# A change to a kernel

A Trainium2 kernel in raw Bass for eight cores. Each change is traced through the code before it is run; then its result is given, and at the end why.

## The inputs

From the reference program:

~~~python
kernel_name = 'mk_xattn_ffn_d4_seqx_r8_1b7636'
~~~

The reference program's inputs, by name, type and shape, before any split over the cores:

~~~text
x: float32 [8, 128, 128]
ctx_1024: float32 [8, 128, 128]
L0_xattn_in_proj_w: float32 [384, 128]
L0_xattn_in_proj_b: float32 [384]
L0_xattn_out_w: float32 [128, 128]
L0_xattn_out_b: float32 [128]
L0_ffn_ln_gamma: float32 [128]
L0_ffn_ln_beta: float32 [128]
L0_ffn_abel_w: float32 [128, 128]
L0_ffn_abel_b: float32 [128]
L0_ffn_moe_gate_w: float32 [128, 8]
L0_ffn_moe_gate_b: float32 [8]
L0_ffn_ew1: float32 [8, 128, 256]
L0_ffn_eb1: float32 [8, 256]
L0_ffn_ew2: float32 [8, 256, 128]
L0_ffn_eb2: float32 [8, 128]
L0_ffn_gens: float32 [3, 128, 128]
L0_ffn_gc_w: float32 [256, 1]
L0_ffn_gc_b: float32 [1]
L1_xattn_Wq: float32 [128, 128]
L1_xattn_bq: float32 [128]
L1_xattn_Wk: float32 [128, 128]
L1_xattn_bk: float32 [128]
L1_xattn_Wv: float32 [128, 128]
L1_xattn_bv: float32 [128]
L1_xattn_Wo: float32 [128, 128]
L1_xattn_bo: float32 [128]
L1_xattn_w1: float32 [64, 3]
L1_xattn_b1: float32 [64]
L1_xattn_w2: float32 [64, 64]
L1_xattn_b2: float32 [64]
L1_xattn_w3: float32 [1, 64]
L1_xattn_b3: float32 [1]
L1_ffn_w1: float32 [8, 512, 128]
L1_ffn_w2: float32 [8, 128, 256]
L1_ffn_router_w: float32 [8, 128]
L2_xattn_Wq: float32 [128, 128]
L2_xattn_Wk: float32 [128, 128]
L2_xattn_Wv: float32 [128, 128]
L2_xattn_Wo: float32 [128, 128]
L2_ffn_w_gate: float32 [512, 128]
L2_ffn_w_up: float32 [512, 128]
L2_ffn_w_down: float32 [128, 512]
L3_xattn_Wq: float32 [128, 512]
L3_xattn_Wkv: float32 [128, 1024]
L3_xattn_null_kv: float32 [2, 64]
L3_xattn_ln_q_g: float32 [512]
L3_xattn_ln_q_b: float32 [512]
L3_xattn_ln_out_g: float32 [512]
L3_xattn_ln_out_b: float32 [512]
L3_xattn_Wout: float32 [512, 128]
L3_ffn_gate_w: float32 [128, 8]
L3_ffn_gate_b: float32 [8]
L3_ffn_w1: float32 [8, 128, 512]
L3_ffn_b1: float32 [8, 512]
L3_ffn_w2: float32 [8, 512, 128]
L3_ffn_b2: float32 [8, 128]
~~~

## The kernel

This version passes the check below. Parts that the changes do not touch are left out, as marked.

~~~python
import concourse.bass as bass
from concourse import mybir
from contextlib import ExitStack
CORES = 8
T, D = 128, 128
NH, HD = 16, 8
GR, HG = 4, 4
E = 8
EPS = 1e-5
NEG = -1.0e30
LOG_T_MIN, LOG_T_MAX = -2.302585092994046, 2.302585092994046
LN2 = 0.6931471805599453
# ... lines 13 to 15 left out
BLOCKS = INNER // 128
# ... lines 17 to 24 left out
PARAM_COLS = dict(
    l0_wq=128, l0_wk=128, l0_wv=128, l0_bq=1, l0_bk=1, l0_bv=1,
# ... lines 27 to 35 left out
MOE_W = [(256, 256, 2), (512, 256, 0), (512, 512, 4)]
EXPERTS_PER_LOAD = 2
def places(cols):
    at, out = 0, {}
    for name, width in cols.items():
        out[name] = (at, width)
        at += width
    return out, at
CONST_AT, CONST_N = places(CONST_COLS)
# ... lines 45 to 51 stand in the diff
    ctx = ExitStack()
    with ctx:
        def sb(name, shape, dt=fp32):
            return ctx.enter_context(nc.sbuf_tensor(name, shape, dt))
        def sem(name):
            return ctx.enter_context(nc.semaphore(name))
        x = sb("x", [T, D])
        ctxT = sb("ctxT", [D, T])
        consts = sb("consts", [128, CONST_N])
# ... lines 61 to 73 left out
        gen, gen2, lift, mid, high, scaled, pw = [early[:, k].rearrange("p (a g n) -> p a g n", a=2, g=3) for k in range(7)]
# ... lines 75 to 79 left out
        def par(name, lo=0, n=None):
            at, width = PARAM_AT[name]
            return params[:, at + lo:at + (width if n is None else lo + n)]
        def row(name, lo=0, n=None):
            at, width = ROW_AT[name]
            return rows[:, at + lo:at + (width if n is None else lo + n)]
# ... lines 86 to 88 left out
        causk = sb("causk", [128, T], bf16)
        ones = sb("ones", [128, 128])
        negln2 = sb("negln2", [128, 1])
        bn = sb("bn", [T, 6])
        mv = sb("mv", [T, 8, 2])
        veps = sb("veps", [T, 9])
        rstd = sb("rstd", [T, 9])
        neghalf = sb("neghalf", [128, 1])
        xn = sb("xn", [T, 8, D])
# ... lines 98 to 107 stand in the diff
        Vz = sb("Vz", [T, NH * 128 + 128])
        def head_columns(half, first):
            at = half * 8 * 128 + first
            return Vz[:, at:at + 8 * (128 + HD)].rearrange("p (h s) -> p h s", s=128 + HD)[:, :, 0:HD]
        negmb = sb("negmb", [T, 3, NH], bf16)
        Ex = sb("Ex", [T, NH * T])
        rinv = sb("rinv", [D, T])
        oT = sb("oT", [D, 3, T])
# ... lines 116 to 128 left out
        ix = sb("ix", [T, 3, 8], u32)
# ... lines 130 to 159 left out
        hgate, hh, hr = [late[:, INNER * k:INNER * (k + 1)] for k in range(3)]
        hq = sb("hq", [T, 512], bf16)
        hqT = sb("hqT", [128, 512], bf16)
        km = sb("km", [128, 5, BLOCKS])
        blocks = lambda a: a.rearrange("p (j n) -> p j n", j=BLOCKS)
        qe, o3, qs, qeT, EkT, Ek, Bd = [late[:, INNER * k:INNER * (k + 1)] for k in range(3, 10)]
        qeT, EkT, Bd = blocks(qeT), blocks(EkT), blocks(Bd)
        nullpart = blocks(late[:, 10 * INNER:10 * INNER + BLOCKS * LD])
# ... lines 168 to 174 stand in the diff
        mv3 = sb("mv3", [T, 2, 2])
        rs3 = sb("rs3", [T, 2])
        ve3 = sb("ve3", [T, 3])
        qh = sb("qh", [T, 3, LH])
        bank = [ctx.enter_context(nc.psum_tensor(f"bank{i}", [128, 512], fp32)) for i in range(8)]
        xnT_at, q_at, oT_at, lg_at = slice(0, 128), slice(128, 256), slice(256, 384), slice(384, 384 + E)
        x_loaded, ctx_loaded, consts_loaded, masks_loaded, gens_loaded, rows_loaded, stored = [sem(n) for n in (
            "x_loaded", "ctx_loaded", "consts_loaded", "masks_loaded", "gens_loaded", "rows_loaded", "stored")]
        params_loaded = [sem(f"params_loaded{i}") for i in range(len(LOADS))]
        moe_loaded = [[sem(f"moe{m}_loaded{i}") for i in range(E // EXPERTS_PER_LOAD)] for m in range(3)]
        ones_made, vz_made, caus_made, bd_made, ident_made, gamma_made, gwo_made = [sem(n) for n in (
            "ones_made", "vz_made", "caus_made", "bd_made", "ident_made", "gamma_made", "gwo_made")]
        dchain, pchain = sem("dchain"), sem("pchain")
# ... lines 188 to 197 stand in the diff
            "gen_ps", "gen2_ready", "lift_ready", "mid_ready", "pw_ready", "sq_ps", "sq_ready")]
        turn_ready = sem("turn_ready")
        high_summed, low_summed = sem("high_summed"), sem("low_summed")
        head_exp_ready, rstd_ps, rstd_row_ready, q_scaled = [sem(n) for n in (
            "head_exp_ready", "rstd_ps", "rstd_row_ready", "q_scaled")]
        centred_ready, late_ready = sem("centred_ready"), sem("late_ready")
        wgt_ready, wT_ps, wT_ready, bias_ps = [sem(n) for n in ("wgt_ready", "wT_ps", "wT_ready", "bias_ps")]
        acc_done = [sem(f"acc_done{m}") for m in range(3)]
        veps_ready, rstd_ready, ve3_ready, rs3_ready, neghalf_made = [sem(n) for n in (
            "veps_ready", "rstd_ready", "ve3_ready", "rs3_ready", "neghalf_made")]
        lg_ps, gap_ready, gap_done = sem("lg_ps"), sem("gap_ready"), sem("gap_done")
        up_ps, h_ready, down_ps = [[sem(f"{n}{m}") for m in range(3)]
                                               for n in ("up_ps", "h_ready", "down_ps")]
        abel_ps, abel_ready, xres_ready, y_ready, yT_ps, yT_ready, r_ps, gz_ready, tanh_ready = [sem(n) for n in (
            "abel_ps", "abel_ready", "xres_ready", "y_ready", "yT_ps", "yT_ready", "r_ps", "gz_ready",
            "tanh_ready")]
        wabs_ready, wtot_ps, wsc_ready, wq_ready = [sem(n) for n in ("wabs_ready", "wtot_ps", "wsc_ready", "wq_ready")]
        xq_ready, xqT_ps, xqT_ready, asc_ready, gu_ps, gate_ready, hq_ready, hqT_ps, hqT_ready, dn_ps = [sem(n) for n in (
            "xq_ready", "xqT_ps", "xqT_ready", "asc_ready", "gu_ps", "gate_ready", "hq_ready", "hqT_ps", "hqT_ready", "dn_ps")]
        kT3_ps, kmax_ready, ekT_ready, ek_ps, ek_ready, v3_ps, v3_ready, ctx_ps, bd_ready, null_ready, null_made = [
            sem(n) for n in ("kT3_ps", "kmax_ready", "ekT_ready", "ek_ps", "ek_ready", "v3_ps", "v3_ready", "ctx_ps",
                             "bd_ready", "null_ready", "null_made")]
        lno_ps, lno_ready, q3_ps, qs_ready, qe_ready, qeT_ps, qeT_ready, o3_ps, o3_ready, o3T_ps, o3T_ready, y3_ps = [sem(n) for n in (
            "lno_ps", "lno_ready", "q3_ps", "qs_ready", "qe_ready", "qeT_ps", "qeT_ready", "o3_ps", "o3_ready", "o3T_ps", "o3T_ready", "y3_ps")]
        block = ctx.enter_context(nc.Block())
        HALVES = [slice(0, INNER // 2), slice(INNER // 2, INNER)]
        HEAD_HALVES = [slice(0, LH // 2), slice(LH // 2, LH)]
# ... lines 225 to 227 left out
        idt6 = ident.unsqueeze(1).broadcast_to([128, 6, 128])
        def flat(a):
            return a.rearrange("p a g n -> p (a g) n")
        TURN = {0: 1, 1: 2, 2: 3, 3: 4, 4: 5, 6: 6, 7: 7}
        CHUNKS = [w2 // 128 for _, w2, _ in MOE_W]
        S_BANKS = [[0, 1, 2, 5], [0, 1, 2, 3], [0, 1, 2, 3]]
        UP_RING = [[0, 1], [0, 1, 5, 3], [0, 1, 2, 3]]
        DOWN_BANKS = [[2, 3, 2, 3, 2, 3, 2, 7], [6, 7, 2], [6, 7]]
        up_at = lambda m, e: bank[UP_RING[m][e % len(UP_RING[m])]]
        down_at = lambda m, e: bank[DOWN_BANKS[m][e % len(DOWN_BANKS[m])]][:, 0:D]
        AV_BANKS = [[2, 5], [5, 3], [1, 2]]
# ... lines 239 to 245 stand in the diff
        LATE = 6
        @block.sync
        def _(sp):
            def load_params(n):
                first, last = LOADS[n]
                lo, hi = PARAM_AT[first][0], sum(PARAM_AT[last])
                sp.dma_start(params[:, lo:hi], params_in[:, lo:hi]).then_inc(params_loaded[n], 16)
            def load_experts(m):
                for i in range(E // EXPERTS_PER_LOAD):
                    e = slice(EXPERTS_PER_LOAD * i, EXPERTS_PER_LOAD * (i + 1))
                    place, to = experts_of([moe0, moe1, moe2][m], m), e
                    if m == 2 and i >= E // EXPERTS_PER_LOAD // 2:
                        sp.wait_ge(down_ps[0], E)
                        place, to = experts_of(moe0, 2), slice(e.start - E // 2, e.stop - E // 2)
# ... lines 260 to 265 left out
            sp.dma_start(gen, gens_in).then_inc(gens_loaded, 16)
# ... lines 267 to 280 left out
        def _(pool):
# ... lines 282 to 298 left out
                nc.gpsimd.memset(head_columns(half, 64 * (1 - half)), 1.0).then_inc(vz_made, 1)
            def value_columns(K):
                pool.wait_ge(v_ready, K + 1)
                if K:
                    pool.wait_ge(av_done, 2 * K)
                for half in range(2):
                    last = nc.gpsimd.tensor_copy(head_columns(half, 64 * half),
                                                 V[:, K, 64 * half:64 * half + 64].rearrange("p (h d) -> p h d", d=HD))
# ... lines 307 to 313 stand in the diff
            def weight_quant(k):
                w = par(("l2_wg", "l2_wu", "l2_wd")[k])
                link(nc.gpsimd.tensor_scalar(wr[:, 0], w, wsc[:, 1, k:k + 1], MAGIC, ALU.mult, ALU.add))
                link(nc.gpsimd.tensor_scalar(wr[:, 1], wr[:, 0], MAGIC, 1.0, ALU.subtract, ALU.min))
                nc.gpsimd.tensor_scalar(wq[:, k, :], wr[:, 1], -1.0, None, ALU.max).then_inc(wq_ready, 1)
                pool.wait_ge(wq_ready, k + 1)
            pool.wait_ge(neghalf_made, 1)
            deviation(0)
            pool.wait_ge(consts_loaded, 16)
            pool.wait_ge(gens_loaded, 16)
            link(nc.gpsimd.tensor_scalar(flat(scaled), flat(gen), X5 / X4 * SCALED, 0.0, ALU.mult, ALU.add))
# ... lines 325 to 329 left out
            nc.gpsimd.tensor_scalar(flat(scaled), flat(gen), SCALED, 0.0, ALU.mult, ALU.add).then_inc(high_summed, 1)
# ... lines 331 to 335 left out
            nc.gpsimd.tensor_scalar(gammac[:], par("ln_gamma"), (1.0 + EPS) ** -0.5, None, ALU.mult).then_inc(gamma_made, 1)
# ... lines 337 to 343 left out
            pool.wait_ge(abel_ready, 1)
            nc.gpsimd.tensor_scalar(abel[:, 1], abel[:, 0], 0.5, None, ALU.mult).then_inc(xres_ready, 1)
            pool.wait_ge(xres_ready, 1)
            nc.gpsimd.tensor_tensor(xres[:, 2], xres[:, 1], abel[:, 1], ALU.add).then_inc(xres_ready, 1)
            pool.wait_ge(masks_loaded, 16)
            nc.gpsimd.tensor_copy(causq[:], const("causal_q"))
            nc.gpsimd.tensor_copy(causk[:], const("causal_k")).then_inc(caus_made, 1)
            head_keys(1)
# ... lines 352 to 359 stand in the diff
            deviation(3)
# ... lines 361 to 367 stand in the diff
            deviation(5)
            weight_quant(2)
            pool.wait_ge(params_loaded[5], 16)
            nc.gpsimd.tensor_tensor(gwo, par("l3_wo").rearrange("p (j d) -> p j d", j=BLOCKS),
                                    par("lno_g").unsqueeze(2).broadcast_to([128, BLOCKS, D]), ALU.mult).then_inc(gwo_made, 1)
            deviation3(0)
            deviation3(1)
            deviation(7)
        @block.scalar
        def _(act):
            copy = lambda dst, src: nc.scalar.activation(dst, src, ACT.Copy)
            def norm_turned(n):
                act.wait_ge(xnT_ps, TURN[n])
                src = bank[4][:, xnT_at]
                if n in (3, 7):
                    copy(rstd_row[:], src).then_inc(centred_ready, 1)
                else:
                    copy(xnT[:, n], src).then_inc(xnT_ready, 1)
            def keys_values(K, ps):
# ... lines 387 to 391 left out
                if K == 2:
                    copy(kT[:, K], bank[ps][:, 0:128]).then_inc(k_ready, 1)
                elif K == 1:
                    nc.scalar.activation(kT[:, K], bank[ps][:, 0:128], ACT.Identity, bias=par(f"l{K}_bk"),
                                         accum_out=ksum[:]).then_inc(k_ready, 1)
                else:
                    nc.scalar.activation(kT[:, K], bank[ps][:, 0:128], ACT.Identity, bias=par(f"l{K}_bk")).then_inc(k_ready, 1)
                if K:
                    values_copied(K, ps)
            def values_copied(K, ps):
                copy(V[:, K], bank[ps][:, 128:256]).then_inc(v_ready, 1)
            def attention(K):
# ... lines 404 to 407 left out
                src = bank[4][:, q_at]
                if K:
                    act.wait_ge(rstd_ps, RSTD_ROWS[2 * K])
                    copy(rstd_row[:], bank[RSTD_BANKS[2 * K]][:, 0:T]).then_inc(rstd_row_ready, 1)
                else:
                    act.wait_ge(q_ps, 1)
                if K == 1:
                    keys_values(2, 3)
                    act.wait_ge(q_scaled, 1)
                    nc.scalar.activation(qT[:, 0], qscaled[:], ACT.Identity, bias=par("l1_bq"),
                                         accum_out=qsum[:]).then_inc(q_ready, 1)
                    linear_keys()
                    for r in range(GR):
                        act.wait_ge(nms_ready, r + 1)
                        for h in range(HG * r, HG * (r + 1)):
                            if h == NH - 2:
                                last.then_inc(stat_half, 1)
                            last = nc.scalar.activation(Ein[:, T * h:T * (h + 1)],
                                                        bank[S_BANKS[1][r]][:, T * (h % HG):T * (h % HG + 1)],
                                                        ACT.Exp, scale=HG_SCALE, bias=nms[:, h:h + 1],
# ... lines 428 to 430 left out
                    for k in range(2):
                        act.wait_ge(mlp_ps, k + 1)
                        nc.scalar.activation(tmlp[:, k, :], bank[4][0:64, NH * k:NH * (k + 1)], ACT.Gelu,
                                             bias=par(f"t_b{k + 1}")[0:64]).then_inc(mlp_ready, 1)
# ... lines 435 to 437 left out
                    act.wait_ge(st_ps, GR + 1)
                    nc.scalar.activation(tinv[:], logt[:], ACT.Exp, scale=-1.0, bias=negln2[:]).then_inc(tinv_ready, 1)
                    act.wait_ge(tinv_ready, 1)
                    for h in range(HG):
                        nc.scalar.activation(Ex[:, T * h:T * (h + 1)], bank[ST_BANKS[1][0]][:, T * h:T * (h + 1)], ACT.Exp,
                                             scale=tinv[:, h:h + 1]).then_inc(head_exp_ready, 1)
                    for r in range(1, GR):
                        cols = slice(HG * T * r, HG * T * (r + 1))
                        act.wait_ge(ein_ready, r)
# ... lines 447 to 457 stand in the diff
                            copy(gen2[:, a], bank[6 + a][:, 0:384].rearrange("p (g n) -> p g n", g=3)).then_inc(gen2_ready, 1)
                    for r in range(GR):
                        act.wait_ge(st_ps, GR * K + r + 1)
                        if K and r == 0:
                            act.wait_ge(av_done, 2 * K)
                        nc.scalar.activation(Ex[:, HG * T * r:HG * T * (r + 1)], bank[ST_BANKS[K][r]][:], ACT.Exp,
                                             scale=HG_SCALE).then_inc(exp_ready, 1)
                    if K == 0:
                        act.preload_act_table(ACT.Gelu)
            def squared_half(k, a):
                act.wait_ge(sq_ps, 2 * k + a + 1)
                return copy(pws[(k + 1) % 2][:, a], bank[6 + a][:, 0:384].rearrange("p (g n) -> p g n", g=3))
            def linear_keys():
                act.wait_ge(kmax_ready, 3)
                for j in range(BLOCKS):
                    nc.scalar.activation(EkT[:, j], bank[6][:, T * j:T * (j + 1)], ACT.Exp, bias=km[:, 1, j:j + 1],
                                         accum_out=km[:, 2, j:j + 1])
                nc.scalar.activation(km[:, 3], km[:, 0], ACT.Exp).then_inc(ekT_ready, 1)
            def experts(m):
                if m:
                    norm_turned([1, 3, 7][m])
                def router():
                    act.wait_ge(gap_ready, m + 1)
                    if m == 1:
                        nc.scalar.activation(pr[:], lg[:, 1], ACT.Exp, bias=sm[:, 1, 0:1],
# ... lines 483 to 489 left out
                for e in range(E):
                    if m != 1 and e == 3:
                        act.wait_ge(wT_ps, 1 if m == 0 else 2)
                        if m == 0:
                            copy(late_wgt[:], bank[4][:, 0:2 * T])
                        copy(wT[:], bank[4][0:E, oT_at]).then_inc(wT_ready, 1)
                    src = up_at(m, e)
# ... lines 497 to 499 left out
                    if m == 1:
                        nc.scalar.activation(hg[:, e % RING], src[:, 0:256], ACT.Tanh, scale=0.5).then_inc(tanh_gate, 1)
                    else:
                        bias_at = sum(MOE_W[m][:2])
                        for c in range(CHUNKS[m]):
                            last = nc.scalar.activation(hs[:, e % RING, 128 * c:128 * (c + 1)], src[:, 128 * c:128 * (c + 1)],
                                                        ACT.Gelu, bias=expert(m, e)[:, bias_at + c:bias_at + c + 1])
# ... lines 507 to 513 left out
                    if m == 1 and 2 <= e < 5:
                        act.wait_ge(params_loaded[4], 16)
                        nc.scalar.activation([qs, qe, o3][e - 2], par(("l2_wg", "l2_wu", "l2_wd")[e - 2]), ACT.Abs,
                                             accum_out=wabs[:, e - 2:e - 1]).then_inc(wabs_ready, 1)
                if m == 0:
                    act.wait_ge(yT_ps, 1)
                    copy(yT[:], bank[4][:, xnT_at]).then_inc(yT_ready, 1)
# ... lines 521 to 530 left out
            def linear_attention():
                norm_turned(6)
                act.wait_ge(lno_ps, 1)
                copy(lno, bank[6][:, 0:256].rearrange("p (k n) -> p k n", k=2)).then_inc(lno_ready, 1)
# ... lines 535 to 537 left out
                for i, c in enumerate(HALVES):
                    act.wait_ge(qeT_ps, i + 1)
                    copy(qeT.rearrange("p j t -> p (j t)")[:, c], bank[QET_BANKS[i]][:, c]).then_inc(qeT_ready, 1)
                for i, c in enumerate(HALVES):
                    act.wait_ge(o3T_ps, i + 1)
                    copy(o3T.rearrange("p j t -> p (j t)")[:, c], bank[O3T_BANKS[i]][:, c]).then_inc(o3T_ready, 1)
# ... lines 544 to 551 left out
            copy(V3, bank[7][:]).then_inc(v3_ready, 1)
# ... lines 553 to 559 left out
        def _(dve):
# ... lines 561 to 569 left out
            mask = const("mask4").unsqueeze(2).broadcast_to([128, HG, T])
            def layer_norm(n):
                src = out_of(n // 2) if n in (1, 3, 5) else x[:]
                link(nc.vector.bn_stats(bn[:], src))
# ... lines 574 to 584 left out
                if n in (2, 3, 4, 5, 7):
                    nc.vector.tensor_scalar(xn[:, n], src, mv[:, n, 0:1], None, ALU.subtract).then_inc(xn_ready, 1)
                    if n == 3:
                        residual(1)
                    if n in (3, 7):
                        dve.wait_ge(rstd_ps, RSTD_ROWS[n])
                        dve.wait_ge(centred_ready, 1 if n == 3 else 2)
                        nc.vector.tensor_tensor(xnT[:, n], rstd_row[:], bank[RSTD_BANKS[n]][:, 0:T],
                                                ALU.mult).then_inc(xnT_ready, 1)
                    return
# ... lines 595 to 606 stand in the diff
                nc.vector.scalar_tensor_tensor(flat(lift), flat(gen), X1 / (X2 * SCALED), flat(gen2), ALU.mult,
                                               ALU.add).then_inc(lift_ready, 1)
            def halves(ps):
                return [(a, bank[ps + a][:, 0:384].rearrange("p (g n) -> p g n", g=3)) for a in range(2)]
            def series_eighth():
                dve.wait_ge(gen_ps, 3)
                dve.wait_ge(high_summed, 1)
                for a, fourth in halves(6):
                    nc.vector.scalar_tensor_tensor(mid[:, a], gen2[:, a], X3 * SCALED ** 2 / FOURTH, fourth, ALU.mult, ALU.add)
                    last = nc.vector.scalar_tensor_tensor(high[:, a], fourth, X7 / X4 * FOURTH, high[:, a], ALU.mult, ALU.add)
                last.then_inc(mid_ready, 1)
            def series_sum(a):
                dve.wait_ge(gen_ps, 4 + a)
# ... lines 620 to 635 left out
            def rotation_step(k):
                dve.wait_ge(sq_ps, 2 * SQUARINGS + k)
                nc.vector.tensor_copy([rot23, rot][k][:, 0:D], bank[6][:, 0:128]).then_inc(sq_ready, 1)
                if k == 1:
                    dve.wait_ge(sq_ready, SQUARINGS + 2)
                    nc.vector.scalar_tensor_tensor(gjunk[:, 1], rot[:, 0:D], 1.0, par("gc_m"), ALU.mult, ALU.mult,
                                                   accum_out=rot[:, D:D + 1]).then_inc(sq_ready, 1)
            def attention(K):
                layer_norm(2 * K)
                if K == 0:
# ... lines 646 to 653 stand in the diff
                        nc.vector.tensor_copy(xnT[:, 2], bank[4][:, xnT_at]).then_inc(xnT_ready, 1)
                        linear_key_maxima()
                    dve.wait_ge(rstd_row_ready, K)
                    dve.wait_ge(q_ps, K + 1)
                    scaled_queries = lambda dst: nc.vector.tensor_tensor(dst, bank[4][:, q_at], rstd_row[:], ALU.mult)
                    if K == 1:
# ... lines 660 to 667 stand in the diff
                else:
                    for r in range(GR):
                        dve.wait_ge(s_ps, GR * K + r + 1)
                        nc.vector.tensor_reduce(negmb[:, K, HG * r:HG * (r + 1)],
                                                bank[S_BANKS[K][r]][:].rearrange("p (s t) -> p s t", s=HG), AX.X, ALU.max,
                                                negate=True).then_inc(max_ready, 1)
                if K == 0:
                    series_fourth()
                for half in range(2):
                    dve.wait_ge(av_done, 2 * K + half + 1)
                    mine, other = slice(64 * half, 64 * half + 64), slice(64 - 64 * half, 128 - 64 * half)
# ... lines 679 to 682 left out
                last.then_inc(oT_ready, 1)
                if K == 0:
                    series_sum(0)
                dve.wait_ge(out_ps, K + 1)
            def residual(K):
                sums[0] += 1
                nc.vector.tensor_copy(x[:], out_of(K)).then_inc(x_ready, 1)
            def link_x(ins):
                sums[0] += 1
                ins.then_inc(x_ready, 1)
                dve.wait_ge(x_ready, sums[0])
            sums = [0]
# ... lines 695 to 701 stand in the diff
                    for h in range(first, end):
                        e = Ein[:, T * h:T * (h + 1)]
# ... lines 704 to 710 stand in the diff
                def maxima_of(heads, scores):
                    link(nc.vector.tensor_reduce(negF[:, heads], scores.rearrange("p (s t) -> p s t", t=T), AX.X, ALU.max,
                                                 negate=True))
                    return nc.vector.tensor_scalar(nms[:, heads], negF[:, heads], HG_SCALE, None, ALU.mult)
                def maxima(r):
                    dve.wait_ge(s_ps, GR + r + 1)
                    maxima_of(slice(HG * r, HG * (r + 1)), bank[S_BANKS[1][r]][:]).then_inc(nms_ready, 1)
                maxima(0)
                maxima(1)
                maxima(2)
                squares(0, HG)
                maxima(3)
                squares(HG, 2 * HG)
                squares(2 * HG, 3 * HG)
                nc.vector.tensor_copy(negmb[:, 1], negF[:]).then_inc(max_ready, GR)
                nc.vector.tensor_scalar(F[:, 1], negF[:], -HG_SCALE / T, None, ALU.mult)
                squares(NH - HG, NH - 2)
                dve.wait_ge(stat_ready, GR)
# ... lines 729 to 743 left out
                for r in range(1, GR):
                    dve.wait_ge(st_ps, GR + r + 1)
                    nc.vector.tensor_tensor(Ein[:, HG * T * r:HG * T * (r + 1)].rearrange("p (s t) -> p s t", s=HG),
                                            bank[ST_BANKS[1][r]][:].rearrange("p (s t) -> p s t", s=HG),
                                            tinv[:, HG * r:HG * (r + 1)].unsqueeze(2).broadcast_to([128, HG, T]),
# ... lines 749 to 755 left out
            def linear_key_shift():
                dve.wait_ge(kmax_ready, 1)
                link(nc.vector.tensor_tensor(km[:, 0], km[:, 0], par("null_k"), ALU.max))
                nc.vector.tensor_scalar(km[:, 1], km[:, 0], -1.0, None, ALU.mult).then_inc(kmax_ready, 1)
                dve.wait_ge(kmax_ready, 2)
                nc.vector.tensor_tensor(km[:, 0], par("null_k"), km[:, 1], ALU.add).then_inc(kmax_ready, 1)
# ... lines 762 to 766 left out
            def linear_context():
# ... lines 768 to 770 left out
                for s in range(2):
                    rr = slice(64 * s, 64 * s + 64)
                    last = nc.vector.tensor_tensor(Bs[rr], bank[6][rr].rearrange("p (j e) -> p j e", j=BLOCKS)[:, :, rr],
                                                   nullpart[rr], ALU.add)
                link(last)
                for s in range(2):
                    rr = slice(64 * s, 64 * s + 64)
                    last = nc.vector.tensor_tensor(Bd[rr, :, rr], Bs[rr],
                                                   km[rr, 4].unsqueeze(2).broadcast_to([64, BLOCKS, LD]), ALU.mult)
                last.then_inc(bd_ready, 1)
            def experts(m):
                layer_norm([1, 3, 7][m])
                if m == 0:
                    dve.wait_ge(xnT_ps, TURN[1])
                    dve.wait_ge(gamma_made, 1)
                    nc.vector.tensor_scalar(xnT[:, 1], bank[4][:, xnT_at], gammac[:], par("ln_beta"), ALU.mult,
# ... lines 787 to 797 left out
                if m == 0:
                    dve.wait_ge(abel_ready, 1)
                    link(nc.vector.scalar_tensor_tensor(gjunk[:, 0], abel[:, 0], 1.0, par("gc_a"), ALU.mult, ALU.mult,
                                                        accum_out=gz[:, 0:1]))
                    nc.vector.tensor_scalar(gz[:, 1:2], gz[:, 0:1], par("gc_b"), 0.5, ALU.add, ALU.mult).then_inc(gz_ready, 1)
# ... lines 803 to 852 left out
            def gated_first(t):
                src = up_at(1, t)
                dve.wait_ge(tanh_gate, t + 1)
                if t >= RING:
                    dve.wait_ge(down_ps[1], t - RING + 1)
                gates[t] = signal(nc.vector.scalar_tensor_tensor(hg[:, t % RING], hg[:, t % RING], 1.0, src[:, 0:256], ALU.add,
# ... lines 859 to 864 left out
            def gate_scores(m):
                dve.wait_ge(lg_ps, m + 1)
                src = bank[4][:, lg_at]
                s = sm[:, m]
                if m == 1:
                    link(nc.vector.tensor_copy(lg[:, 1], src))
                    nc.vector.tensor_reduce(s[:, 0:1], lg[:, 1], AX.X, ALU.max, negate=True).then_inc(gap_ready, 1)
                else:
                    link(nc.vector.tensor_tensor(lg[:, m], src, par("l0_gate_b" if m == 0 else "l3_gate_b"), ALU.add))
# ... lines 874 to 948 left out
            def linear_attention():
# ... lines 950 to 958 left out
                for i, c in enumerate(HALVES):
                    last = nc.vector.scalar_tensor_tensor(qg[:, 0, c], bank[i][:, c], mv3[:, 0, 0:1], par("lnq_g")[:, c],
# ... lines 961 to 963 left out
                normed = [signal(nc.vector.scalar_tensor_tensor(qg[:, 1, c], qg[:, 0, c], rs3[:, 0:1], par("lnq_b")[:, c], ALU.mult,
# ... lines 965 to 969 left out
                for i, h in enumerate(HEAD_HALVES):
                    dve.wait_ge(dchain, topped[i])
                    nc.vector.tensor_tensor(heads(qs)[:, h], heads(qg[:, 1])[:, h],
                                            qh[:, 0, h].unsqueeze(2).broadcast_to([T, LH // 2, LD]),
# ... lines 974 to 977 left out
                for i, h in enumerate(HEAD_HALVES):
                    dve.wait_ge(o3_ps, i + 1)
                    nc.vector.tensor_tensor(heads(o3)[:, h], heads(bank[O3_BANKS[i]][:])[:, h],
                                            qh[:, 2, h].unsqueeze(2).broadcast_to([T, LH // 2, LD]), ALU.mult).then_inc(o3_ready, 1)
# ... lines 982 to 1003 left out
        def _(pe):
            mm = nc.tensor.matmul
            def keys_values(K, ps):
                wk, wv = par(f"l{K}_wk"), par(f"l{K}_wv")
# ... lines 1008 to 1015 left out
            def scale_row(n):
                pe.wait_ge(rstd_ready, n + 1 if n < 6 else n)
                mm(bank[RSTD_BANKS[n]][:, 0:T], rstd[:, n:n + 1].broadcast_to([T, D]), ident, start=True,
                   stop=True).then_inc(rstd_ps, 1)
            def attention(K):
                g = GR * K
                turn_norm(2 * K)
                if K == 0:
                    keys_values(0, 3)
                else:
                    keep_clock(1, 5)
                    scale_row(2 * K)
                pe.wait_ge(xnT_ready, TURN[2 * K])
# ... lines 1029 to 1047 stand in the diff
                    for s in range(HG):
                        h = HG * r + s
                        last = mm(dst[:, T * s:T * (s + 1)], negmb[:, K, h:h + 1].broadcast_to([T, T]), identb[:],
                                  start=False, stop=True, skip_group_check=True)
                    last.then_inc(st_ps, 1)
                def values(r):
                    if r == 0:
                        pe.wait_ge(vz_ready, K + 1)
                    if K != 1 or r:
                        pe.wait_ge(exp_ready, g + r + 1)
                    for h in range(HG * r, HG * (r + 1)):
                        half = h // 8
                        if K == 1 and r == 0:
                            pe.wait_ge(head_exp_ready, h + 1)
                        last = mm(av_at(K, half), Vz[:, 128 * h:128 * (h + 1)], Ex[:, T * h:T * (h + 1)],
# ... lines 1063 to 1071 stand in the diff
                    for j in range(BLOCKS):
                        last = nc.tensor.transpose(bank[6][:, 128 * j:128 * (j + 1)], EkT[:, j], ident)
                    last.then_inc(ek_ps, 1)
# ... lines 1075 to 1082 stand in the diff
                    keep_clock(2, 5)
                    pe.wait_ge(feat_ready, 1)
                    for a in range(3):
                        last = mm(bank[4][0:64, 0:NH], par("t_w1", 64 * a, 64), F[:, a], start=a == 0, stop=a == 2)
                    last.then_inc(mlp_ps, 1)
                    pe.wait_ge(mlp_ready, 1)
                    mm(bank[4][0:64, NH:2 * NH], par("t_w2")[0:64], tmlp[:, 0], start=True, stop=True).then_inc(mlp_ps, 1)
                    keep_clock(1, 5)
                    mm(bank[5][:, 0:NH], ones[0:1], par("t_b3")[0:1].broadcast_to([1, NH]), start=True, stop=False)
                    pe.wait_ge(mlp_ready, 2)
                    mm(bank[5][:, 0:NH], par("t_w3")[0:64], tmlp[:, 1], start=False, stop=True).then_inc(mlp_ps, 1)
                    pe.wait_ge(ek_ready, 1)
                    pe.wait_ge(v3_ready, 1)
                    for j in range(BLOCKS):
                        cols = slice(128 * j, 128 * (j + 1))
                        last = mm(bank[6][:, cols], Ek[:, cols], V3[:, cols], start=True, stop=True)
                    last.then_inc(ctx_ps, 1)
                    keep_clock(2, 3)
# ... lines 1101 to 1125 stand in the diff
                    values(1)
                    pe.wait_ge(lift_ready, 1)
                    product(gen2, lift, 6).then_inc(gen_ps, 1)
# ... lines 1129 to 1144 stand in the diff
                    less_maxima(3)
                    values(1)
                    values(2)
                    values(3)
                if K < 2:
                    pe.wait_ge(rows_loaded, 16)
                    pe.wait_ge(params_loaded[1], 16)
                    mm(out_of(K), par(f"l{K}_bv").broadcast_to([D, T]), par(f"l{K}_wo"), start=True, stop=False)
# ... lines 1153 to 1155 left out
                if K == 0:
                    pe.wait_ge(mid_ready, 1)
                    for a in range(2):
                        product_half(mid, high, 6, a).then_inc(gen_ps, 1)
                pe.wait_ge(oT_ready, K + 1)
                mm(out_of(K), oT[:, K], par(f"l{K}_wo"), start=False, stop=True).then_inc(out_ps, 1)
            def causal(r):
                mm(bank[S_BANKS[2][r]][:], identb[:], causq[:].unsqueeze(1).broadcast_to([128, HG, T]), start=True, stop=False)
            def causal_turned(r):
                mm(bank[ST_BANKS[2][r]][:], identb[:], causk[:].unsqueeze(1).broadcast_to([128, HG, T]), start=True, stop=True)
# ... lines 1166 to 1168 left out
            def linear_keys():
                pe.wait_ge(params_loaded[3], 16)
                for j in range(BLOCKS):
                    last = mm(bank[6][:, T * j:T * (j + 1)], par("l3_wk", 128 * j, 128), ctxT[:], start=True, stop=True)
                last.then_inc(kT3_ps, 1)
            def linear_values():
                pe.wait_ge(params_loaded[3], 16)
                mm(bank[7][:], ctxT[:], par("l3_wv"), start=True, stop=True).then_inc(v3_ps, 1)
            def product_half(left, right, ps, a):
                for k in range(3):
                    last = mm(bank[ps + a][:, 128 * k:128 * k + 128], left[:, 1 - a, k, :], right[:, a, k, :], start=True,
                              stop=True)
                return last
            def product(left, right, ps):
                product_half(left, right, ps, 0)
                return product_half(left, right, ps, 1)
            def squaring(k, halves=(0,)):
# ... lines 1186 to 1190 left out
                if k < SQUARINGS - 1:
                    for a in halves:
                        product_half(power, power, 6, a).then_inc(sq_ps, 1)
# ... lines 1194 to 1207 left out
            def experts(m):
# ... lines 1209 to 1217 left out
                def router():
                    mm(bank[4][:, lg_at], xnT[:, n], par(["l0_gate", "l1_gate", "l3_gate"][m]), start=True,
                       stop=True).then_inc(lg_ps, 1)
                if m == 0:
                    router()
                    mm(bank[5][:, 0:128], ones[0:1, 0:T], row("abel_b"), start=True, stop=False)
                    mm(bank[5][:, 0:128], xnT[:, n], par("abel_w"), start=False, stop=True).then_inc(abel_ps, 1)
                def up(e):
# ... lines 1226 to 1230 left out
                    for c in range(w1 // 128):
                        cols = slice(128 * c, 128 * (c + 1))
                        last = mm(up_at(m, e)[:, cols], expert(m, e)[:, cols], xnT[:, n], start=True, stop=True)
# ... lines 1234 to 1248 left out
                def router_turned():
                    pe.wait_ge(wgt_ready, m + 1)
                    if m == 0:
                        pe.wait_ge(abel_ready, 1)
                        for i in range(2):
                            mm(bank[4][:, T * i:T * (i + 1)], wgt[:, 0, LATE + i:LATE + i + 1].broadcast_to([T, D]), ident,
                               start=True, stop=True)
                    nc.tensor.transpose(bank[4][0:E, oT_at], wgt[:, m], ident).then_inc(wT_ps, 1)
                def second_biases():
                    pe.wait_ge(wT_ready, 1 if m == 0 else 2)
                    mm(bank[5][:, 0:D], wT[:], par("l0_b2" if m == 0 else "l3_b2")[0:E], start=True, stop=True).then_inc(bias_ps, 1)
# ... lines 1260 to 1308 left out
            def linear_attention():
# ... lines 1310 to 1313 left out
                for i, c in enumerate(HALVES):
                    mm(bank[i][:, c], xnT[:, 6], par("l3_wq")[:, c], start=True, stop=True).then_inc(q3_ps, 1)
                pe.wait_ge(gwo_made, 1)
                for j in range(BLOCKS):
                    mm(bank[6][:, 0:128], par("lno_b", j, 1).broadcast_to([128, T]), par("l3_wo", 128 * j, 128),
                       start=j == 0, stop=j == BLOCKS - 1)
                for j in range(BLOCKS):
                    last = mm(bank[6][:, 128:256], ones[:], gwo[:, j], start=j == 0, stop=j == BLOCKS - 1, skip_group_check=True)
                last.then_inc(lno_ps, 1)
                keep_clock(9)
                for j in range(BLOCKS):
                    cols = slice(128 * j, 128 * (j + 1))
                    pe.wait_ge(qe_ready, j // 2 + 1)
                    turned = nc.tensor.transpose(bank[QET_BANKS[j // 2]][:, cols], qe[:, cols], ident)
# ... lines 1328 to 1337 left out
                for j in range(BLOCKS):
                    cols = slice(128 * j, 128 * (j + 1))
                    pe.wait_ge(o3_ready, j // 2 + 1)
                    turned = nc.tensor.transpose(bank[O3T_BANKS[j // 2]][:, cols], o3[:, cols], ident)
# ... lines 1342 to 1344 left out
                for j in range(BLOCKS):
                    pe.wait_ge(o3T_ready, j // 2 + 1)
                    last = mm(bank[5][:, 0:128], o3T[:, j], gwo[:, j], start=j == 0, stop=j == BLOCKS - 1)
# ... lines 1348 to 1367 left out
            causal_turned(0)
            pe.wait_ge(x_ready, 4)
            causal_turned(1)
# ... lines 1371 to 1377 left out
def kernel(**inputs):
# ... lines 1379 to 1387 left out
    def wide(v, k=128):
        return np.broadcast_to(np.reshape(v, (1, -1)), (k, v.size))
# ... lines 1390 to 1398 left out
    p["l0_bq"], p["l0_bk"], p["l0_bv"] = col(b[0:D]), col(b[D:2 * D]), col(b[2 * D:])
# ... lines 1400 to 1409 left out
    p["t_w3"] = pad(np.broadcast_to(g["L1_xattn_w3"].T, (64, 128)))
# ... lines 1411 to 1426 left out
    c = dict(ident=np.eye(128), iota8=np.broadcast_to(np.arange(8), (128, 8)),
             mask4=(part[:, None] // HD % HG == np.arange(HG)), ind16=(part[:, None] // HD == np.arange(NH)),
             causal_q=np.where(part[None, :] > part[:, None], NEG, 0.0),
             causal_k=np.where(part[:, None] > part[None, :], NEG, 0.0))
    consts = np.concatenate([c[name].astype(np.float32) for name in CONST_COLS], axis=1)
# ... lines 1432 to 1450 left out
    args.append(nc.dram_tensor("out", (T, D), mybir.dt.float32, kind="ExternalOutput").ap())
# ... lines 1452 to 1454 left out
~~~

## The check

Each version is built for the chip and then run in the instruction-level simulator with its race detector on. The run must end, and the outputs must be finite and agree with the reference within bounds. A version can fail by a data race, a semaphore race, a deadlock, NaN or inf, wrong values, a read of memory that it has not written, or a refusal by the build. The simulator fills memory that was never written with NaN and refuses most reads of bytes that still belong to an earlier tile. The race detector takes semaphore waits and drains, with what follows from them, as order. Queue order serves between TensorE's matmuls and transposes, except in the row-tile case below; on another engine it does not order a compute instruction's write after an earlier compute instruction's read, whatever the distance. It also counts as data races, when nothing orders them, two engines on one PSUM bank and 32-partition quadrant, reads included; two matmuls from different row tiles of one tiling mode into one bank and quadrant; and two Pool instructions in which different Q7 cores both read or both write the same 16 partitions, the cores being counted from each operand's start partition. A wait on an engine's compute instruction covers its earlier compute instructions. Most reads of SBUF or PSUM bytes last written under another tensor's name are refused, padding included.

## Change 1, to the kernel above

~~~diff
--- before.py
+++ after.py
@@ -45,7 +45,7 @@
 PARAM_AT, PARAM_N = places(PARAM_COLS)
 ROW_AT, ROW_N = places(ROW_COLS)
 def build(nc, x_in, ctx_in, gens_in, consts_in, params_in, rows_in, moe0_in, moe1_in, moe2_in, out):
-    fp32, bf16, f32r, u32 = mybir.dt.float32, mybir.dt.bfloat16, mybir.dt.float32r, mybir.dt.uint32
+    fp32, bf16, u32 = mybir.dt.float32, mybir.dt.bfloat16, mybir.dt.uint32
     ALU, ACT, AX = mybir.AluOpType, mybir.ActivationFunctionType, mybir.AxisListType
     moe_in = [moe0_in, moe1_in, moe2_in]
     HG_SCALE = HD ** -0.5
@@ -98,10 +98,7 @@
         xnT = sb("xnT", [D, 8, T])
         kT = sb("kT", [D, 3, T])
         V = sb("V", [T, 3, D])
-        Kmr = sb("Kmr", [D, HG * T], f32r)
-        Qm = sb("Qm", [D, HG * T])
         Km = sb("Km", [D, HG * T])
-        qTr = sb("qTr", [D, 2, T], f32r)
         qT = sb("qT", [D, 2, T])
         rstd_row = sb("rstd_row", [D, T])
         qscaled = sb("qscaled", [D, T])
@@ -168,7 +165,7 @@
         qg = late[:, 0:2 * INNER].rearrange("p (k n) -> p k n", k=2)
         gwo, V3 = blocks(wr[:, 0]), wr[:, 1]
         Bs = gjunk[:].rearrange("p k (s n) -> p (k s) n", n=LD)
-        o3T = blocks(Qm[:])
+        o3T = blocks(Km[:])
         lno = half_diff[:]
         bn3 = sb("bn3", [T, 2, 6])
         bnq = sb("bnq", [T, 2, 6])
@@ -188,10 +185,10 @@
         x_ready, mv_ready, xn_ready, xnT_ps, xnT_ready = [sem(n) for n in (
             "x_ready", "mv_ready", "xn_ready", "xnT_ps", "xnT_ready")]
         kv_ps, k_ready, km_ready, v_ready = [sem(n) for n in ("kv_ps", "k_ready", "km_ready", "v_ready")]
-        q_ps, q_ready, qm_ready, s_ps, max_ready, st_ps, exp_ready, av_done, oT_ready, out_ps = [
-            sem(n) for n in ("q_ps", "q_ready", "qm_ready", "s_ps", "max_ready", "st_ps", "exp_ready", "av_done",
+        q_ps, q_ready, s_ps, max_ready, st_ps, exp_ready, av_done, oT_ready, out_ps = [
+            sem(n) for n in ("q_ps", "q_ready", "s_ps", "max_ready", "st_ps", "exp_ready", "av_done",
                              "oT_ready", "out_ps")]
-        vz_ready, qr_ready, tanh_gate = sem("vz_ready"), sem("qr_ready"), sem("tanh_gate")
+        vz_ready, tanh_gate = sem("vz_ready"), sem("tanh_gate")
         nms_ready, stat_ready, stat_half, feat_ready, mlp_ps, mlp_ready, logt_ready, tinv_ready, ein_ready = [sem(n) for n in (
             "nms_ready", "stat_ready", "stat_half", "feat_ready", "mlp_ps", "mlp_ready", "logt_ready", "tinv_ready", "ein_ready")]
         gen_ps, gen2_ready, lift_ready, mid_ready, pw_ready, sq_ps, sq_ready = [sem(n) for n in (
@@ -239,7 +236,7 @@
         av_at = lambda K, half: bank[AV_BANKS[K][half]][:, 0:T]
         OUT_BANKS = [3, 2, 5]
         out_of = lambda K: bank[OUT_BANKS[K]][:, 0:D]
-        ST_BANKS = [[3, 4, 0, 1], [7, 0, 1, 2], [6, 7, 5, 0]]
+        ST_BANKS = [[3, 4, 0, 1], [7, 0, 1, 2], [6, 7, 5, 4]]
         RSTD_BANKS = {2: 0, 3: 6, 4: 5, 7: 6}
         RSTD_ROWS = {2: 1, 3: 2, 4: 3, 7: 4}
         LAG = [2, 3, 2]
@@ -307,7 +304,8 @@
                 last.then_inc(vz_ready, 1)
             def head_keys(K):
                 pool.wait_ge(k_ready, K + 1)
-                in_group((Km if K == 1 else Kmr)[:], kT[:, K]).then_inc(km_ready, 1)
+                pool.wait_ge(st_ps, GR * K)
+                in_group(Km[:], kT[:, K]).then_inc(km_ready, 1)
             def in_group(dst, src):
                 return nc.gpsimd.tensor_tensor(dst.rearrange("p (s t) -> p s t", s=HG), src.unsqueeze(1).broadcast_to([D, HG, T]),
                                                const("mask4").unsqueeze(2).broadcast_to([D, HG, T]), ALU.mult)
@@ -352,8 +350,6 @@
             deviation(2)
             pool.wait_ge(sq_ready, SQUARINGS + 2)
             nc.gpsimd.memset(Bd, 0.0).then_inc(bd_made, 1)
-            pool.wait_ge(q_ready, 1)
-            in_group(Qm[:], qT[:, 0]).then_inc(qm_ready, 1)
             pool.wait_ge(null_ready, 1)
             nc.gpsimd.tensor_tensor(nullpart, km[:, 3].unsqueeze(2).broadcast_to([128, BLOCKS, LD]),
                                     par("null_v").unsqueeze(1).broadcast_to([128, BLOCKS, LD]), ALU.mult).then_inc(null_made, 1)
@@ -361,7 +357,7 @@
             value_columns(2)
             head_keys(2)
             deviation(4)
-            pool.wait_ge(qm_ready, 3)
+            pool.wait_ge(q_ready, 3)
             pool.wait_ge(wsc_ready, 1)
             weight_quant(0)
             weight_quant(1)
@@ -447,11 +443,8 @@
                         last = nc.scalar.activation(Ex[:, cols], Ein[:, cols], ACT.Exp)
                         last.then_inc(exp_ready, 2 if r == 1 else 1)
                 else:
-                    if K == 2:
-                        act.wait_ge(q_ready, 2)
-                        copy(qTr[:, 1], qT[:, 1]).then_inc(qr_ready, 1)
                     if K == 0:
-                        nc.scalar.activation(qTr[:, 0], src, ACT.Identity, bias=par("l0_bq")).then_inc(qr_ready, 1)
+                        nc.scalar.activation(qT[:, 0], src, ACT.Identity, bias=par("l0_bq")).then_inc(q_ready, 1)
                         values_copied(0, 3)
                         for a in range(2):
                             act.wait_ge(gen_ps, a + 1)
@@ -595,12 +588,6 @@
                 dve.wait_ge(rstd_ready, n + 1 if n < 6 else n)
                 nc.vector.tensor_scalar(xn[:, n], src, mv[:, n, 0:1], rstd[:, n:n + 1], ALU.subtract,
                                         ALU.mult).then_inc(xn_ready, 1)
-            def masked(dst, src, bias):
-                dst = dst.rearrange("p (s t) -> p s t", s=HG)
-                src = src.unsqueeze(1).broadcast_to([128, HG, T])
-                if bias is None:
-                    return nc.vector.tensor_tensor(dst, src, mask, ALU.mult)
-                return nc.vector.scalar_tensor_tensor(dst, src, bias, mask, ALU.add, ALU.mult)
             def series_fourth():
                 dve.wait_ge(gens_loaded, 16)
                 dve.wait_ge(gen2_ready, 2)
@@ -646,8 +633,6 @@
                     dve.wait_ge(consts_loaded, 16)
                     nc.vector.tensor_copy(identb[:], ident).then_inc(ident_made, 1)
                     masked_keys()
-                    dve.wait_ge(qr_ready, 1)
-                    masked(Qm[:], bank[4][:, q_at], par("l0_bq")).then_inc(qm_ready, 1)
                 if K:
                     if K == 1:
                         dve.wait_ge(xnT_ps, TURN[2])
@@ -660,8 +645,6 @@
                         scaled_queries(qscaled[:]).then_inc(q_scaled, 1)
                     else:
                         scaled_queries(qT[:, 1]).then_inc(q_ready, 1)
-                        dve.wait_ge(q_ready, 2)
-                        masked(Qm[:], qT[:, 1], None).then_inc(qm_ready, 1)
                 if K == 1:
                     linear_key_shift()
                     statistics()
@@ -695,7 +678,8 @@
             def masked_keys():
                 dve.wait_ge(params_loaded[0], 16)
                 dve.wait_ge(k_ready, 1)
-                masked(Kmr[:], kT[:, 0], None).then_inc(km_ready, 1)
+                nc.vector.tensor_tensor(Km[:].rearrange("p (s t) -> p s t", s=HG), kT[:, 0].unsqueeze(1).broadcast_to([D, HG, T]),
+                                        mask, ALU.mult).then_inc(km_ready, 1)
             def statistics():
                 def squares(first, end):
                     dve.wait_ge(stat_half, 1) if end == NH - 2 else dve.wait_ge(stat_ready, (end - 1) // HG + 1)
@@ -704,7 +688,7 @@
                         last = nc.vector.scalar_tensor_tensor(Ex[:, T * h:T * (h + 1)], e, 1.0, e, ALU.mult, ALU.mult,
                                                               accum_out=zsum[:, 1, h:h + 1])
                     return last
-                dve.wait_ge(q_ready, 1)
+                dve.wait_ge(q_ready, 2)
                 dve.wait_ge(k_ready, 2)
                 link(nc.vector.tensor_scalar(F[:, 0], const("ind16"), qsum[:], ksum[:], ALU.mult, ALU.mult))
                 nc.vector.tensor_scalar(F[:, 0], F[:, 0], HG_SCALE / (T * T), None, ALU.mult)
@@ -1029,19 +1013,23 @@
                 mm(bank[4][:, q_at], par(f"l{K}_wq"), xnT[:, 2 * K], start=True, stop=True).then_inc(q_ps, 1)
                 if K == 1:
                     keep_clock(4, 5)
+                if K == 0:
+                    pe.wait_ge(gens_loaded, 16)
+                    product_half(gen, gen, 6, 0).then_inc(gen_ps, 1)
                 if K == 2:
                     pe.wait_ge(rstd_row_ready, 2)
                     causal_turned(2)
                 def scores(r):
                     rr = slice(32 * r, 32 * r + 32)
                     dst = bank[S_BANKS[K][r]]
-                    if K == 1:
-                        mm(dst[:], qT[rr, 0], Km[rr], start=True, stop=True).then_inc(s_ps, 1)
-                    else:
-                        mm(dst[:], qTr[rr, K // 2], Kmr[rr], start=K == 0, stop=True).then_inc(s_ps, 1)
-                def scores_turned(r):
-                    rr = slice(32 * r, 32 * r + 32)
-                    mm(bank[ST_BANKS[K][r]][:], kT[rr, K], Qm[rr], start=K < 2, stop=True, skip_group_check=K == 2)
+                    mm(dst[:], qT[rr, K // 2], Km[rr], start=K < 2, stop=True).then_inc(s_ps, 1)
+                def scores_turned(*groups):
+                    for s in range(HG):
+                        cols = slice(T * s, T * (s + 1))
+                        for r in groups:
+                            rr = slice(32 * r, 32 * r + 32)
+                            mm(bank[ST_BANKS[K][r]][:, cols], Km[rr, cols], qT[rr, K // 2], start=K < 2, stop=True,
+                               skip_group_check=K == 2)
                 def less_maxima(r):
                     pe.wait_ge(max_ready, g + r + 1)
                     dst = bank[ST_BANKS[K][r]]
@@ -1063,9 +1051,9 @@
                                   start=h % 8 == 0, stop=h % 8 == 7)
                     if r % 2 == 1:
                         last.then_inc(av_done, 1)
+                pe.wait_ge(q_ready, K + 1)
+                pe.wait_ge(km_ready, K + 1)
                 if K == 1:
-                    pe.wait_ge(q_ready, 1)
-                    pe.wait_ge(km_ready, 2)
                     for r in range(GR):
                         scores(r)
                     pe.wait_ge(ekT_ready, 1)
@@ -1075,8 +1063,6 @@
                     for r in range(GR):
                         if r:
                             pe.wait_ge(stat_ready, r)
-                        else:
-                            pe.wait_ge(qm_ready, 2)
                         scores_turned(r)
                     for r in range(GR):
                         less_maxima(r)
@@ -1101,25 +1087,18 @@
                     for r in range(GR):
                         values(r)
                 elif K == 0:
-                    pe.wait_ge(gens_loaded, 16)
-                    product_half(gen, gen, 6, 0).then_inc(gen_ps, 1)
-                    pe.wait_ge(qr_ready, 1)
-                    pe.wait_ge(km_ready, 1)
                     for r in range(GR):
                         scores(r)
-                    pe.wait_ge(qm_ready, 1)
                     pe.wait_ge(v_ready, 1)
-                    scores_turned(0)
-                    scores_turned(1)
+                    scores_turned(0, 1)
                     pe.wait_ge(gen2_ready, 1)
                     for k in range(3):
                         last = nc.tensor.transpose(bank[7][:, 128 * k:128 * (k + 1)], gen2[:, 0, k, :], ident)
                     last.then_inc(gen_ps, 1)
                     pe.wait_ge(ident_made, 1)
                     less_maxima(0)
-                    scores_turned(2)
                     less_maxima(1)
-                    scores_turned(3)
+                    scores_turned(2, 3)
                     less_maxima(2)
                     less_maxima(3)
                     values(0)
@@ -1129,16 +1108,11 @@
                     values(2)
                     values(3)
                 else:
-                    pe.wait_ge(qr_ready, 2)
-                    pe.wait_ge(km_ready, 3)
                     for r in range(GR):
                         scores(r)
-                    pe.wait_ge(qm_ready, 3)
-                    for r in range(GR - 1):
-                        scores_turned(r)
+                    causal_turned(3)
+                    scores_turned(*range(GR))
                     less_maxima(0)
-                    causal_turned(3)
-                    scores_turned(3)
                     less_maxima(1)
                     less_maxima(2)
                     values(0)
~~~

### Trace

1. The diff in order.
- `f32r`, `Kmr`, `Qm` and `qTr` go. `Km` and `qT` (fp32) serve all three attentions.
- `o3T` becomes `blocks(Km[:])`.
- Semaphores `qm_ready` and `qr_ready` go.
- `ST_BANKS[2]` changes its last bank from 0 to 4.
- Pool: `head_keys` writes `Km` after a new wait `st_ps >= GR*K`. The Pool `Qm` write goes, and `qm_ready >= 3` becomes `q_ready >= 3`.
- ACT: the `qTr[:, 1]` copy goes. K=0 writes `qT[:, 0]` and increments `q_ready`.
- DVE: `masked` and its `Qm` writes go. `masked_keys` writes `Km`. `statistics` waits for `q_ready >= 2`.
- PE: the first gen product moves earlier. `scores` has one form. `scores_turned(*groups)` issues one 128-column matmul per head, with `Km` stationary and `qT` moving. Waits become `q_ready`/`km_ready >= K+1`. K=0 groups (0,1) and (2,3). K=2 places `causal_turned(3)` before all the turned scores.

2. `q_ready` count. The increments are ACT at K=0 (1), ACT at K=1 (2) and DVE at K=2 through `scaled_queries(qT[:, 1])` (3). PE waits for 1, 2, 3. `statistics` waits for 2, since it reads `qsum`. Pool waits for 3. All values are reached in sequence, because each later query depends on the preceding attention.

3. Can `Km` be overwritten while it is still read? K=0 is written by DVE (`km_ready` 1). Pool's K=1 write waits for `st_ps >= 4`, and K=2 for `st_ps >= 8`. `st_ps` rises once per `less_maxima`, four per attention, and the fourth of an attention follows all its `scores` and `scores_turned` on PE. The Trainium skill's tensor engine page says matmuls start and complete in program order, so the reads are finished. Closed.

4. Can the new Pool waits form a cycle? `head_keys(1)` needs attention 0's maxima. Its printed inputs are DVE keys, ACT queries and the generator steps, and Pool's printed generator work comes earlier in its queue. `head_keys(2)` waits for `st_ps >= 8`, but the preceding `value_columns(2)` already waits for `av_done >= 4`, which comes after those. No cycle is added by the printed lines.

5. Bank reuse at K=0: `ST_BANKS[0] = [3, 4, 0, 1]`. Bank 3 holds ACT's key and value sources; `v_ready >= 1` covers them. Bank 4 holds the query source read by ACT; `q_ready >= 1` covers it. Banks 0 and 1 are read by DVE's maxima; `less_maxima(0)` and `less_maxima(1)` wait for `max_ready` 1 and 2 before `scores_turned(2, 3)`. No collision.

6. Bank 4 at K=2: DVE reads it in `scaled_queries(qT[:, 1])`, whose increment makes `q_ready` 3. PE waits for 3 before `causal_turned(3)`. Banks 6, 7, 5 and 4 are disjoint from score banks 0–3. In the interleaved `scores_turned`, different row tiles (rows 0, 32, 64, 96) write different banks. Closed.

7. Algebra of the turned scores. `Km[d, s, key]` is the key times `mask4[d, s]`. With `lhsT = Km[rr, cols]` and `rhs = qT[rr, K // 2]`, the output is [key, query] for head 4r+s. The shapes are 32×128 and 32×128 into 128×128, so the product itself is right.

8. What do the flags do? In K=0, group r=0 writes bank 3 in four matmuls:
- s=0: columns 0–127, `start=K < 2` is True
- s=1: columns 128–255, True
- s=2: columns 256–383, True
- s=3: columns 384–511, True

The Trainium skill's PSUM page states that a `first_mm` matmul clears the written-bits of the whole 2 KiB bank over the quadrants it writes, leaving the data, then sets them only for its own columns. All four cover 128 partitions. After s=1 the bits of 0–127 are clear; after s=2 those of 128–255; after s=3 only columns 384–511 are set. The data of all four heads is still present.

9. Is anything accumulated afterwards? `less_maxima(0)` issues, for each s, `mm(dst[:, T * s:T * (s + 1)], negmb[...], identb[:], start=False, stop=True, skip_group_check=True)` into that bank. For s=0, columns 0–127 have clear bits, so the matmul overwrites: the score is replaced by the negated maximum. s=1 and s=2 behave alike. Only s=3 adds. Before the change one 512-column matmul set every bit of the bank, so the additions worked.

10. Does the interleaving of (0, 1) alter this? Bank 3 and bank 4 each receive their own sequence s=0..3 with True four times. The same holds for banks 0 and 1 with groups (2, 3). The transposes between them go to bank 7. Nothing restores the bits.

11. K=1: banks 7, 0, 1, 2 each receive four True matmuls, then `less_maxima`. Three of four heads again lose their scores. K=2: `causal_turned(r)` writes all 512 columns with start True, then `scores_turned` and `less_maxima` use False and add, so this one is right.

12. Consequence at K=0. ACT computes `Exp(HG_SCALE * bank)`. For heads with s=0, 1, 2 the exponent is only minus the query's maximum, equal for all keys. Numerator and the ones-columns denominator share that factor, so the attention becomes uniform over the keys: finite for ordinary maxima, with no mask at this layer in the printed code. Twelve of sixteen heads return the mean of V. In K=1 the same loss also removes the scores that the temperature multiplies. The residual stream, and with it the router choices, differ clearly from the reference.

13. Could the builder refuse first? Each turned matmul has start and stop True at K<2, in closed disjoint groups, and the additions carry `skip_group_check=True`. At K=2 the skip flag is set. Operands are fp32 SBUF into fp32 PSUM at row starts 0/32/64/96. Nothing printed is illegal.

14. `o3T` over `Km` keeps the tensor's own name and is written by ACT in linear attention, after the K=2 scores have led to the residual. Some allocations and other layers are left out and do not bear on step 9.

15. Forecast: ordering looks sound throughout, while the per-head start flags clear one another's written-bits on every schedule. The certain fault is finite wrong attention in the first two layers, so a value mismatch is expected.

Verdict before the run: it gives wrong values (chance of passing: 4 in 100).

### Result

The version produced NaN or inf.

~~~text
NonfiniteError: dt.float32@bank7_set:[[512, 128], [1, 128]]_acted has 384 nonfinite elements, 2.34375%
~~~

## Trying a fix

Steps 8, 9 and 11 found it. The 384 nonfinite elements of a 128 by 128 activation over `bank7` match three query columns over all 128 keys: the lost scores leave minus the maximum times `tinv`, enough to overflow. Only head `s == 0` may start a bank.

~~~diff
--- before.py
+++ after.py
@@ -1029,6 +1029,6 @@
                         for r in groups:
                             rr = slice(32 * r, 32 * r + 32)
-                            mm(bank[ST_BANKS[K][r]][:, cols], Km[rr, cols], qT[rr, K // 2], start=K < 2, stop=True,
-                               skip_group_check=K == 2)
+                            mm(bank[ST_BANKS[K][r]][:, cols], Km[rr, cols], qT[rr, K // 2], start=K < 2 and s == 0, stop=True,
+                               skip_group_check=K == 2 or s > 0)
                 def less_maxima(r):
                     pe.wait_ge(max_ready, g + r + 1)
~~~

The first head clears the bank's bits, and the other heads find theirs clear, overwrite and set them. All four column ranges are then marked when `less_maxima` adds. Groups in one interleave use different banks, so no start reaches another group's bits. The group flag matches the form `less_maxima` already uses. What remains is a hidden ordering fault in left-out lines around the shared `Km` or bank 4, which the printed waits make unlikely. Chance of passing: 88 in 100.

The patched version passed the check.

The run confirms that keeping the start flag on head `s == 0` removes the NaN or inf, with the values within bounds; the patched version was not run on a chip. The patch cures the fault, adds no wait and gives up nothing of the change. `skip_group_check=K == 2 or s > 0` only admits the pattern to the group check, and no run tested it alone. Three query columns is a likely reading, since the message names no columns.

## Why change 1 failed

The deciding rule is the one from the Trainium skill's PSUM page in step 8, with its second half: a matmul without `first_mm` adds where the written-bit is set and overwrites where it is clear.

Before the change, one 512-column matmul per bank cleared and set every bit, so the maxima in `less_maxima` were added. With the repaired flag the heads after the first find clear bits, overwrite and set them. By the same page a chip would compute the same wrong exponents with no PSUM error (not run).

The trace in hindsight. Steps 8 to 11 reach the cause. The false forecast is in step 15, "finite wrong attention in the first two layers", and the verdict follows it. Step 12 worked out the exponent only for K=0, "finite for ordinary maxima", and step 11 said of K=1 merely that heads "lose their scores".

It was assumed that the exponent stays small once the score is gone. The score minus its maximum is near or below zero; the negated maximum alone has no such bound and is positive where every score of a query is negative. At K=1 it is scaled by `tinv`, from `Exp` of `-logt` plus `negln2`. If `LOG_T_MIN` bounds `logt`, as its name suggests, `tinv` can reach 10/2 = 5. An overflow past about 88 then needs a negated maximum of only about 18. That would have put NaN or inf ahead of wrong values as a real candidate. The input magnitudes themselves are not printed. The patched version changes only these flags and passes.

To carry over. When one wide matmul into a PSUM bank is split by columns and something accumulates afterwards, check that no later piece carries the start flag ahead of that accumulation. If a maximum subtraction then loses its score, evaluate the following exponential at its largest scale before calling the error finite.
